# A change to a kernel

A Trainium2 kernel in raw Bass for eight cores. Each change is traced through the code before it is run; then its result is given, and at the end why.

## The inputs

From the reference program:

~~~python
kernel_name = 'mk_seq_postln_d1_jaxref_r4_e8eba2'
~~~

The reference program's inputs, by name, type and shape, before any split over the cores:

~~~text
L0_attn_x: float32 [1, 4096, 512]
L0_attn_Wq: float32 [512, 512]
L0_attn_Wk: float32 [512, 512]
L0_attn_Wv: float32 [512, 512]
L0_attn_Wg: float32 [512, 512]
L0_attn_Wp: float32 [512, 512]
L0_ffn_W_up: float32 [2048, 512]
L0_ffn_W_gate: float32 [2048, 512]
L0_ffn_W_down: float32 [512, 2048]
~~~

## The kernel

This version passes the check below. Parts that the changes do not touch are left out, as marked.

~~~python
from contextlib import ExitStack
import numpy as np
import concourse.bass as bass
import concourse.mybir as mybir
from concourse.alu_op_type import AluOpType as ALU
ACT = mybir.ActivationFunctionType
AX = mybir.AxisListType
F32 = mybir.dt.float32
F32R = mybir.dt.float32r
F16 = mybir.dt.float16
F8 = mybir.dt.float8e4
P = 128
CORES = 8
TOKENS, D, E = 4096, 512, 2048
KT = D // P
ET = E // P
OWN = TOKENS // CORES
TT = OWN // P
PREFIX = (TOKENS - OWN) // P
BLOCK_OF_CORE = (7, 5, 2, 0, 6, 4, 3, 1)
FIRST = 4
PAIRS = (PREFIX - FIRST) // 2
# ... lines 23 to 26 left out
PIECE = 1024
MATS = 3
PER_MAT = D * E // (P * PIECE)
PIECES = MATS * PER_MAT
RESIDENT = 4
SPARE = 4
# ... lines 33 to 35 left out
XO, WQ, WG, WP = 0, 2, 4, 6
# ... lines 37 to 45 left out
UP, GATE = range(2)
# ... lines 47 to 50 left out
FULL = EARLY + PLAIN + OWNED
# ... lines 52 to 56 left out
PAIRED = [use for q in range(1, PAIRS) for use in quarters(q)]
SPLIT = ([("fv", 0), ("fv", 1)] + EARLY[FIRST:] + [("fv", 2), ("fv", 3)] + PLAIN + PAIRED
         + [use for use in OWNED if use[0] != "g"])
ORDER_FULL = {use: n + 1 for n, use in enumerate(FULL)}
# ... lines 61 to 70 left out
K_A, V_B, V_A, K_B = range(4)
def product(q, name):
    return len(PRODUCTS) * (q - 1) + PRODUCTS.index(name) + 1
def quarter(q, which):
    return 4 * (q - 1) + which + 1
def added(q, which):
    return 3 * (q - 1) + (K_A, V_B, K_B).index(which) + 1
def snapshot(q, name):
    return 3 * (q - 1) + ("P1", "P6", "P5").index(name) + 1
def x_split(q):
    return 1 + 2 * q
def scaled(use):
    return use[0] in ("k", "q", "g")
def parts_of_chunk(c):
    kinds = ("fk", "fv") if c < FIRST else ("pk", "pv")
    return max(ORDER_SPLIT[kind, c] for kind in kinds)
STREAM = RESIDENT + SPARE
CODED_FROM = [STREAM + 1, STREAM + 2]
# ... lines 89 to 99 stand in the diff
CODED_FROM = {0: 3, 1: 8}
def summed(t):
    return SUM_ORDER.index(t) + 1
def coded(t):
    return CODE_ORDER.index(t) + 1
def first_load(t):
    return min(n for n, load in enumerate(LOADS) if load[0] == t)
def last_load(t):
    return max(n for n, load in enumerate(LOADS) if load[0] == t)
def earlier_in_slot(n):
    return [i for i in range(n) if LOADS[i][1] == LOADS[n][1]]
def freed_in(n):
    t = LOADS[n][0]
    uses = SUMS if last_load(t) != n else CODES
    return min((q for q in uses if t in uses[q]), default=PAIRS)
def loads_at(q):
    return [n for n in range(len(LOADS)) if earlier_in_slot(n) and freed_in(earlier_in_slot(n)[-1]) == q]
def build(nc, x_first, x_rows, x_pairs, x_own_t, x_own_rows, w_vk, w_late, w_ffn, out):
    ctx = ExitStack()
    def sem(name):
        return ctx.enter_context(nc.semaphore(name))
    def sb(name, shape, dt, where=ctx):
        return where.enter_context(nc.sbuf_tensor(name, shape, dt))
    def overlay(*lives):
        made = []
        for n, life in enumerate(lives):
            stack = ctx if n == len(lives) - 1 else ExitStack()
            made.append([sb(*buffer, stack) for buffer in life])
            if stack is not ctx:
                stack.close()
        return made
    causal = sb("causal", [P, P], F32)
    ident = sb("ident", [P, P], F32)
    ones = sb("ones", [P, P], F32)
    warm = sb("warm", [P, 1], F32)
    minus_half = sb("minus_half", [P, FIRST], F32)
    minus_one = sb("minus_one", [P, 2], F32)
    norm = sb("norm", [P, PREFIX], F32R)
    rest = sb("rest", [P, PREFIX], F32)
    ident_r = sb("ident_r", [P, P], F32R)
    ssq = sb("ssq", [P, PREFIX], F32)
    rms = sb("rms", [P, PREFIX], F32)
    ssq_own = sb("ssq_own", [P, TT], F32)
    rms_own = sb("rms_own", [P, TT], F32)
    asum = sb("asum", [P, PIECES], F32)
    msum = sb("msum", [P, MATS], F32)
    msum_all = sb("msum_all", [P, MATS], F32)
    scale = sb("scale", [P, MATS], F32)
    thr = sb("thr", [P, MATS], F32)
    nthr = sb("nthr", [P, MATS], F32)
    ffn_scale = sb("ffn_scale", [P, 6], F32)
    stats = sb("stats", [P, TT, 6], F32)
    ln = sb("ln", [P, TT, 2], F32)
    rstd = sb("rstd", [P, TT], F32)
    shift = sb("shift", [P, TT], F32)
    stats2 = sb("stats2", [P, TT + 1, 6], F32)
    ln2 = sb("ln2", [P, TT, 2], F32)
    rstd2 = sb("rstd2", [P, TT], F32)
    (raw_vk, raw_first), (_, stage_e), (codes,) = overlay(
        [("raw_vk", [P, KT, 2, D], F32), ("raw_first", [P, KT, FIRST * P], F32)],
        [("codes_first", [P, PER_MAT, PIECE], F8), ("stage_e", [P, SPARE, PIECE], F32)],
        [("codes", [P, MATS * ET, D], F8)])
# ... lines 162 to 171 stand in the diff
        [("late", [P, LATE_SLOTS, 2, D], F32)])
    (x_raw,), (rows_own,) = overlay(
        [("x_raw", [P, X_SLOTS, 2, KT, P], F32)],
        [("rows_own", [P, TT, D], F32)])
    (_, even_raw), (x_even,), (qT,) = overlay(
# ... lines 177 to 186 stand in the diff
        [("x_odd", [P, 2, 7, HALF], F32R), ("stage_s", [P, PIECE], F32)],
        [("gate_place", [P, KT, OWN], F32), ("stage_c", [P, 2, PIECE], F32)],
        [("gateT", [P, KT, OWN], F32), ("sT", [P, 2, (4 + 3 + 2 + 1) * P], F32R)])
    (u32, y32, yT, silu_u, h32), (kT, v_own), (kv_parts,) = overlay(
        [("u32", [P, TT, D], F32), ("y32", [P, TT, D], F32), ("yT", [P, 2, KT, OWN], F16), ("silu_u", [P, 2, OWN], F32),
         ("h32", [P, OWN], F32)],
# ... lines 193 to 205 stand in the diff
    def combined_raw(q):
        return odd_raw if q % 2 else even_raw
    def slot_of_piece(s):
        if s < RESIDENT:
# ... lines 210 to 216 stand in the diff
            return state[n]
        if kind == "fv":
            return work[n]
        if use in PLAIN:
            return work[PLAIN.index(use)]
        return work[(ORDER_OWN[use] + 3) % 4]
    bank_x, bank_z = work[0], work[2]
    def bank_y(q):
        return work[1] if q % 2 else work[3]
    def norm_bank(q):
        return bank_y(q)
    def slot32(use):
        return t32[:, (ORDER_SPLIT[use] - 1) % T_SLOTS, :]
    def columns(use):
        return OWN - P * use[1] if use[0] == "s" else D
    def parts_of(use, part):
        kind, n = use
        if kind == "k":
            return kT[:, part, n, :]
        if kind == "q":
            return qT[:, part, n, :]
        if kind == "v":
            return v_own[:, n, part, :]
        if kind == "s":
            return score_parts(n, part)
        return kv_parts[:, n % KV_SLOTS, kind in ("fv", "pv"), part, :]
    def score_parts(j, part):
        first = sum(OWN - P * i for i in range(j))
        return sT[:, part, first:first + OWN - P * j]
    warm_ready, ones_ready, consts_ready, fill_done = (sem(n) for n in ("warm_ready", "ones_ready", "consts_ready", "fill_done"))
    first_loaded = [sem(f"first_loaded{k}") for k in range(KT)]
# ... lines 248 to 254 stand in the diff
    product_done, snapshot_taken, quarter_added, quarter_silu = (
        sem(n) for n in ("product_done", "snapshot_taken", "quarter_added", "quarter_silu"))
    late_loaded = [sem(f"late_loaded{s}") for s in range(LATE_SLOTS)]
    rows_own_loaded = sem("rows_own_loaded")
    firsthi_ready, firstlo_ready = sem("firsthi_ready"), sem("firstlo_ready")
    whi_ready, wlo_ready, latehi_ready, latelo_ready = (sem(n) for n in ("whi_ready", "wlo_ready", "latehi_ready", "latelo_ready"))
    ssq_own_ready, ms_own_ready, rms_own_ready, row_spread, rms_row_ready = (
        sem(n) for n in ("ssq_own_ready", "ms_own_ready", "rms_own_ready", "row_spread", "rms_row_ready"))
    bank_full, bank_read, bank_scaled, function_done = (sem(n) for n in ("bank_full", "bank_read", "bank_scaled", "function_done"))
    masked, hi_ready, lo_ready = sem("masked"), sem("hi_ready"), sem("lo_ready")
    ssq_ready, rms_eps_ready, rms_ready = sem("ssq_ready"), sem("rms_eps_ready"), sem("rms_ready")
    xhi_ready, xlo_ready = sem("xhi_ready"), sem("xlo_ready")
    chunk_done, state_done = sem("chunk_done"), sem("state_done")
    abs_done, msum_ready, msum_all_ready, thr_ready = (sem(n) for n in ("abs_done", "msum_ready", "msum_all_ready", "thr_ready"))
    small, scales_ready = sem("small"), sem("scales_ready")
    below_ready, piece_coded = sem("below_ready"), sem("piece_coded")
    kvhi_ready, kvlo_ready = sem("kvhi_ready"), sem("kvlo_ready")
    o_done, gated, oghi_ready, oglo_ready = (sem(n) for n in ("o_done", "gated", "oghi_ready", "oglo_ready"))
    wp_done, u_ready, stats_ready, mean_ready, var_ready, rstd_ready, shift_ready, y_ready = (
        sem(n) for n in ("wp_done", "u_ready", "stats_ready", "mean_ready", "var_ready", "rstd_ready", "shift_ready", "y_ready"))
    yT_done, yThi_ready, yTlo_ready = sem("yT_done"), sem("yThi_ready"), sem("yTlo_ready")
    up_done, gate_done, down_done = sem("up_done"), sem("gate_done"), sem("down_done")
    silu_ready, h_ready, hhi_ready, hlo_ready = (sem(n) for n in ("silu_ready", "h_ready", "hhi_ready", "hlo_ready"))
    z_ready, stats2_ready, mean2_ready, centred, var2_ready, rstd2_ready = (
        sem(n) for n in ("z_ready", "stats2_ready", "mean2_ready", "centred", "var2_ready", "rstd2_ready"))
    out_ready, last_half_ready, out_stored = sem("out_ready"), sem("last_half_ready"), sem("out_stored")
# ... lines 281 to 291 left out
    def wait_piece(engine, n):
        engine.wait_ge(piece_loaded[LOADS[n][1]], 16 * (len(earlier_in_slot(n)) + 1))
# ... lines 294 to 297 left out
    def _(sp):
        def load_rows(n):
            if n >= X_SLOTS:
                sp.wait_ge(ssq_ready, 2 * (n - X_SLOTS) + 2)
            sp.dma_start(rows[:, n % X_SLOTS], x_rows[n]).then_inc(rows_loaded[n % X_SLOTS], 16)
        def load_x(q):
            if q >= X_SLOTS:
                sp.wait_ge(xlo_ready, max(1, 2 * (q - X_SLOTS)))
            sp.dma_start(x_raw[:, q % X_SLOTS], x_pairs[q]).then_inc(x_loaded[q % X_SLOTS], 16)
        def load_piece(n):
            t, slot = LOADS[n]
            if earlier_in_slot(n):
                before = earlier_in_slot(n)[-1]
                old = LOADS[before][0]
                if last_load(old) == before:
                    sp.wait_ge(piece_coded, coded(old))
                else:
                    sp.wait_ge(abs_done, summed(old))
            sp.dma_start(slot_of_piece(slot), w_ffn[t]).then_inc(piece_loaded[slot], 16)
        def load_late(n):
            if n >= LATE_SLOTS:
                sp.wait_ge(latelo_ready, n - LATE_SLOTS + 1)
            src = x_own_t[n - XO] if n < WQ else w_late[n - WQ]
            sp.dma_start(late[:, n % LATE_SLOTS], src).then_inc(late_loaded[n % LATE_SLOTS], 16)
        for k in range(KT):
            sp.dma_start(raw_first[:, k, :], x_first[k]).then_inc(first_loaded[k], 16)
            for n in (V_, K_):
                sp.dma_start(raw_vk[:, k, n, :], w_vk[k, n]).then_inc(vk_loaded[k][n], 16)
# ... lines 326 to 331 left out
        for n in range(RESIDENT):
            load_piece(n)
        sp.wait_ge(firstlo_ready, KT)
        for n in range(RESIDENT, RESIDENT + 2):
            load_piece(n)
# ... lines 337 to 339 left out
        sp.wait_ge(bank_full, len(EARLY))
        load_piece(STREAM)
        sp.wait_ge(traw_ready, 4)
        for n in range(RESIDENT + 2, RESIDENT + 4):
            load_piece(n)
        for q in range(PAIRS):
            if 0 < q and q + 3 < PAIRS:
                load_rows(q + 5)
            if 0 < q and q + 2 < PAIRS:
                load_x(q + 2)
            if q == PAIRS - 2:
                sp.wait_ge(xlo_ready, 2 * (PAIRS - 1))
                sp.dma_start(rows_own[:], x_own_rows).then_inc(rows_own_loaded, 16)
                sp.wait_ge(ssq_ready, PREFIX)
                for n in range(2):
                    load_late(XO + n)
            for n in loads_at(q):
                load_piece(n)
        for n in range(2):
            load_late(WQ + n)
        sp.wait_ge(product_done, product(PAIRS - 1, "P4"))
# ... lines 361 to 366 stand in the diff
            load_piece(n)
        for n in range(2):
            load_late(WP + n)
        for tt in range(TT - 1):
            sp.wait_ge(out_ready, tt + 1)
            sp.dma_start(out[tt], y32[:, tt, :]).then_inc(out_stored, 16)
        for done, half in zip(((out_ready, TT), (last_half_ready, 1)), LAST_PARTS):
            sp.wait_ge(*done)
            sp.dma_start(out[TT - 1][:, half], y32[:, TT - 1, half]).then_inc(out_stored, 16)
        sp.wait_ge(out_stored, 16 * (TT + 1))
    @block.tensor
    def _(pe):
        def passes(dst, lhs, rhs, start, stop):
            for n, (a, b) in enumerate(PARTS):
                mm = pe.matmul(dst, lhs(a), rhs(b), start=start and n == 0, stop=stop and n == 2, skip_group_check=True)
            return mm
        def free_bank(use):
            n = ORDER_OWN[use]
            if n == 0:
                pe.wait_ge(quarter_silu, quarter(PAIRS - 2, V_A))
            elif n == 1:
                pe.wait_ge(quarter_added, added(PAIRS - 1, K_A))
            elif n == 2:
                pe.wait_ge(quarter_silu, quarter(PAIRS - 1, V_A))
            elif n == 3:
                pe.wait_ge(quarter_added, added(PAIRS - 1, K_B))
            else:
                wait_bank_read(pe, OWN_RING[n - 4])
        def early(kind, n, k, parts):
            for t in range(FIRST):
# ... lines 397 to 399 left out
                if k == KT - 1 and parts[-1] == PARTS[-1]:
                    mm.then_inc(bank_full, 1)
        def project(kind, n, c):
# ... lines 403 to 408 left out
            mm.then_inc(bank_full, 1)
        def multiply(q, dst, block, other, start=True):
            for k in range(2):
                mm = passes(dst[:], lambda a: x_parts(q)[:, a, block, k * P:(k + 1) * P], lambda b: other(b, k), start and k == 0, k == 1)
# ... lines 413 to 417 left out
        def of_t(n):
            return lambda b, k: w_t[:, b, n, k, :]
# ... lines 420 to 432 left out
        def add_to_state(c, tiles=range(KT)):
# ... lines 434 to 436 left out
            for t in tiles:
                mm = passes(state[t][:], lambda a: kv_parts[:, c % KV_SLOTS, 0, a, t * P:(t + 1) * P],
                            lambda b: kv_parts[:, c % KV_SLOTS, 1, b, :], c == 0, c == PREFIX - 1)
                if c == PREFIX - 1:
                    mm.then_inc(state_done, 1)
                elif t == KT - 1:
                    mm.then_inc(chunk_done, 1)
        def pair(q):
# ... lines 445 to 450 left out
            else:
                pe.wait_ge(quarter_added, added(q - 1, K_A))
            multiply(q, bank_x, A12, k_rows(2))
            if q + 1 < PAIRS:
# ... lines 455 to 463 left out
            else:
                pe.wait_ge(quarter_added, added(q - 1, K_B))
# ... lines 466 to 472 left out
            pe.wait_ge(quarter_added, added(q, V_B))
# ... lines 474 to 476 left out
        def own_transposed(kind, weight, m, needed=None):
            free_bank((kind, m))
            for k in range(KT):
                if needed is not None and m == 0:
                    pe.wait_ge(latelo_ready, needed + k // 2 + 1)
                mm = passes(bank((kind, m))[:], lambda a: weight[:, a, k, m * P:(m + 1) * P], lambda b: x_own[:, b, k, :],
                            k == 0, k == KT - 1)
            mm.then_inc(bank_full, 1)
        def own_v(t):
            free_bank(("v", t))
            for k in range(KT):
                mm = passes(bank(("v", t))[:], lambda a: x_own[:, a, k, t * P:(t + 1) * P], lambda b: w_kv[:, V_, b, k, :],
                            k == 0, k == KT - 1)
            mm.then_inc(bank_full, 1)
        def scores(j):
            free_bank(("s", j))
            for m in range(KT):
                if j == 0:
                    pe.wait_ge(lo_ready, ORDER_SPLIT["q", m])
                mm = passes(bank(("s", j))[:, 0:OWN - P * j], lambda a: kT[:, a, m, j * P:(j + 1) * P],
                            lambda b: qT[:, b, m, j * P:OWN], m == 0, m == KT - 1)
            mm.then_inc(bank_full, 1)
        def against_state(m):
            for k in range(KT):
                passes(state[m][:], lambda a: kv[:, a, k, m * P:(m + 1) * P], lambda b: qT[:, b, k, :], k == 0, False)
        def own_values(m):
            for j in range(TT):
                if m == 0:
                    pe.wait_ge(lo_ready, ORDER_SPLIT["s", j])
                mm = passes(state[m][:, j * P:OWN], lambda a: v_own[:, j, a, m * P:(m + 1) * P],
# ... lines 507 to 509 left out
        for _ in range(WARM_UP):
            pe.matmul(state[0][:, 0:P], ones[:], ones[:], start=True, stop=True, skip_group_check=True)
# ... lines 512 to 530 left out
        project("pv", V_, b)
        add_to_state(2)
        add_to_state(3)
        for q in range(1, PAIRS):
            pair(q)
        pe.wait_ge(rms_own_ready, 1)
        free_bank(("n", 0))
        for t in range(TT):
            mm = pe.matmul(bank(("n", 0))[:, t * P:(t + 1) * P], rms_own[:, t:t + 1].broadcast_to((P, P)), ident[:], start=t == 0,
                           stop=True, skip_group_check=True)
        mm.then_inc(row_spread, 1)
        pe.wait_ge(latelo_ready, WQ)
        own_transposed("k", w_kv[:, K_], 0)
        add_to_state(PREFIX - 2)
        own_transposed("k", w_kv[:, K_], 1)
        add_to_state(PREFIX - 1)
        for m in range(2, KT):
            own_transposed("k", w_kv[:, K_], m)
# ... lines 549 to 557 stand in the diff
        for m in range(KT):
            against_state(m)
            own_values(m)
        def project_out(tt, k):
            mm = passes(work[tt][:], lambda a: ogT[:, a, k, tt * P:(tt + 1) * P], lambda b: w_out[:, b, k, :],
                        k == 0, k == KT - 1)
            if k == KT - 1:
                mm.then_inc(wp_done, 1)
        def transpose_y(tt):
            pe.wait_ge(y_ready, tt + 1)
            for k in range(KT):
                mm = pe.transpose(work[tt][:, k * P:(k + 1) * P], y32[:, tt, k * P:(k + 1) * P], ident[:])
            mm.then_inc(yT_done, 1)
        pe.wait_ge(latelo_ready, LATE)
        for k in range(KT - 1):
            pe.wait_ge(oglo_ready, k + 1)
            for tt in range(2):
# ... lines 575 to 587 left out
        def expand(t, which, first=0, last=TT - 1):
            dst, done = (state[t % 2], up_done) if which == UP else (state[2 + t % 2], gate_done)
            cols = slice(first * P, (last + 1) * P)
            for k in range(KT):
                for part in range(2):
                    mm = pe.matmul(dst[:, cols], codes[:, which * ET + t, k * P:(k + 1) * P], yT[:, part, k, cols],
# ... lines 594 to 596 left out
        def contract(t, dst, tt, cols=slice(0, D)):
            for part in range(2):
                mm = pe.matmul(dst, hT[:, part, t, tt * P:(tt + 1) * P], codes[:, 2 * ET + t, cols],
# ... lines 600 to 628 left out
                contract(t, work[tt][:], tt)
        for dst, half in zip(LAST_BANKS, LAST_PARTS):
            for t in range(ET):
                contract(t, dst[:, 0:half.stop - half.start], TT - 1, half)
    @block.scalar
    def _(act):
        def split_early(k):
            act.wait_ge(first_loaded[k], 16)
            act.activation(x_early[:, 0, k, :], raw_first[:, k, :], ACT.Copy).then_inc(firsthi_ready, 1)
            for n in (V_, K_):
                act.wait_ge(vk_loaded[k][n], 16)
                act.activation(w_kv[:, n, 0, k, :], raw_vk[:, k, n, :], ACT.Copy).then_inc(whi_ready, 1)
        def split_late(n):
            wait_late(act, n)
            ks = slice(2 * (n % 2), 2 * (n % 2) + 2)
            if n < WQ:
                act.wait_ge(piece_coded, max(coded(t) for t, slot in LOADS if slot < RESIDENT and last_load(t) == LOADS.index((t, slot))))
# ... lines 646 to 652 stand in the diff
            act.activation(dst, late[:, n % LATE_SLOTS], ACT.Copy).then_inc(latehi_ready, 1)
        def function_of(use):
            kind, n = use
            if kind == "g":
                wait_bank_read(act, use)
                act.activation(gateT[:, n, :], gateT[:, n, :], ACT.Tanh, scale=0.5).then_inc(function_done, 1)
                return
            e, cols = ORDER_SPLIT[use], columns(use)
            if scaled(use):
                wait_bank_read(act, use)
                act.activation(slot32(use), slot32(use), ACT.Silu).then_inc(function_done, 1)
                act.wait_ge(function_done, ORDER_COLUMNS[use])
            else:
                act.wait_ge(bank_full, ORDER_FULL[use])
                if e > T_SLOTS:
                    act.wait_ge(lo_ready, e - T_SLOTS)
                if kind == "s":
                    act.activation(slot32(use)[:, 0:cols], bank(use)[:, 0:cols], ACT.Copy).then_inc(bank_read, 1)
                    act.wait_ge(masked, n + 1)
                else:
                    act.wait_ge(*((rms_own_ready, 1) if kind == "v" else (rms_ready, 1 if n < FIRST else 2)))
                    norms = rms_own if kind == "v" else rms
                    act.activation(slot32(use), bank(use)[:], ACT.Silu, scale=norms[:, n:n + 1]).then_inc(bank_read, 1)
                    act.wait_ge(bank_read, ORDER_ROWS[use])
            if kind in ("pk", "pv"):
                act.wait_ge(chunk_done, n - KV_SLOTS + 1)
            elif kind == "k":
                act.wait_ge(chunk_done, PREFIX - 2)
            elif kind == "v":
                act.wait_ge(state_done, KT)
            elif kind == "q":
                act.wait_ge(product_done, product(PAIRS - 1, "P4"))
            elif kind == "s":
                act.wait_ge(piece_coded, PIECES)
            act.activation(parts_of(use, 0), slot32(use)[:, 0:cols], ACT.Copy).then_inc(hi_ready, 1)
        def silu_of(q, which):
# ... lines 689 to 694 left out
            else:
                act.wait_ge(quarter_added, added(q, which))
                src = slot32(use)
            act.activation(slot32(use), src, ACT.Silu, scale=rest[:, use[1]:use[1] + 1]).then_inc(quarter_silu, 1)
        def high_of(q, which):
# ... lines 700 to 702 left out
            act.activation(parts_of(use, 0), slot32(use), ACT.Copy).then_inc(hi_ready, 1)
        def keep(q, name, dst):
            act.wait_ge(product_done, product(q, name))
            if name == "P1" and q > 1:
                act.wait_ge(quarter_added, added(q - 1, V_B))
            elif name == "P6" and q > 1:
                act.wait_ge(quarter_added, added(q - 1, K_B))
            elif name == "P5":
                act.wait_ge(quarter_added, added(q, K_A))
            act.activation(dst[:], bank_y(q)[:], ACT.Copy).then_inc(snapshot_taken, 1)
# ... lines 713 to 717 left out
        def split_plain():
            wait_x(act, 0)
            act.activation(x_even[:, 0, 0:4, :], x_raw[:, 0].rearrange("p c k t -> p (c k t)"), ACT.Copy).then_inc(xhi_ready, 1)
        def wait_x_parts(q):
            if q == 1:
                act.wait_ge(bank_full, len(EARLY))
            elif q == 2:
                act.wait_ge(bank_full, len(EARLY) + len(PLAIN))
            else:
                act.wait_ge(product_done, product(q - 2, "P4"))
        def split_x(q):
            act.wait_ge(x_scaled, q)
            wait_x_parts(q)
            act.activation(x_parts(q)[:, 0, 0:3, :], x_raw[:, q % X_SLOTS].rearrange("p c k t -> p (c k t)")[:, 0:3 * HALF],
                           ACT.Copy).then_inc(xhi_ready, 1)
        def split_combined(q):
            act.wait_ge(combined, 4 * q)
            act.activation(x_parts(q)[:, 0, 3:7, :], combined_raw(q)[:], ACT.Copy).then_inc(xhi_ready, 1)
        def sum_piece(t):
            wait_piece(act, first_load(t))
            act.wait_ge(abs_done, summed(t) - 1)
            if summed(t) == PIECES:
                act.wait_ge(ssq_own_ready, TT)
            act.activation(magnitudes[:], slot_of_piece(LOADS[first_load(t)][1]), ACT.Abs, accum_out=asum[:, t:t + 1]).then_inc(abs_done, 1)
        def square_own(t):
            act.wait_ge(rows_own_loaded, 16)
            act.wait_ge(abs_done, PIECES - 1)
# ... lines 745 to 753 left out
        for use in SPLIT[:2]:
            function_of(use)
        square_x(0)
        for use in SPLIT[2:2 + FIRST]:
            function_of(use)
        square_x(1)
        for use in SPLIT[2 + FIRST:2 * FIRST]:
            function_of(use)
        function_of(PLAIN[0])
        function_of(PLAIN[1])
        sum_piece(SUMS[0][0])
        function_of(PLAIN[2])
        square_x(2)
        split_x(1)
        function_of(PLAIN[3])
# ... lines 769 to 771 left out
        for q in range(1, PAIRS):
            if q > 1:
                silu_of(q - 1, K_B)
            keep(q, "P1", of_p1_p5)
            if q > 1:
                high_of(q - 1, K_B)
            silu_of(q, K_A)
            high_of(q, K_A)
            if q + 2 < PAIRS:
                square_x(q + 2)
            if q + 1 < PAIRS:
# ... lines 783 to 786 left out
            keep(q, "P6", of_p6)
            if q + 1 < PAIRS:
                split_combined(q + 1)
            else:
# ... lines 791 to 793 left out
                split_late(XO)
            keep(q, "P5", of_p1_p5)
# ... lines 796 to 798 left out
            high_of(q, V_B)
            for t in SUMS[q][1:]:
                sum_piece(t)
            if q == PAIRS - 1:
                split_late(XO + 1)
            silu_of(q, V_A)
            high_of(q, V_A)
        silu_of(PAIRS - 1, K_B)
        high_of(PAIRS - 1, K_B)
        split_late(WQ)
        function_of(("k", 0))
        split_late(WQ + 1)
        for m in range(1, KT):
            function_of(("k", m))
        for n, use in enumerate(("v", t) for t in range(TT)):
            if n < 2:
                split_late(WG + n)
# ... lines 816 to 831 stand in the diff
        def norm_y(tt):
            act.wait_ge(shift_ready, tt + 1)
            act.activation(y32[:, tt, :], u32[:, tt, :], ACT.Identity, scale=rstd[:, tt:tt + 1],
                           bias=shift[:, tt:tt + 1]).then_inc(y_ready, 1)
        def high_y(tt):
            act.wait_ge(yT_done, tt + 1)
            act.activation(yT[:, 0, :, tt * P:(tt + 1) * P], work[tt][:].rearrange("p (k t) -> p k t", k=KT), ACT.Copy,
                           scale=ROW_SCALE).then_inc(yThi_ready, 1)
        for tt in range(TT):
            norm_y(tt)
            high_y(tt)
        act.wait_ge(scales_ready, 3)
        for t in range(ET):
            act.wait_ge(up_done, t + 1)
            if t >= 2:
                act.wait_ge(h_ready, t - 1)
            act.activation(silu_u[:, t % 2, :], state[t % 2][:], ACT.Silu, scale=ffn_scale[:, 0:1]).then_inc(silu_ready, 1)
            act.wait_ge(h_ready, t + 1)
            act.activation(hT[:, 0, t, :], h32[:], ACT.Copy).then_inc(hhi_ready, 1)
        last = y32[:, TT - 1, LAST_PARTS[1]]
        act.wait_ge(centred, 1)
        act.wait_ge(rstd2_ready, TT)
        act.activation(last, last, ACT.Copy, scale=rstd2[:, TT - 1:TT]).then_inc(last_half_ready, 1)
    @block.vector
    def _(dve):
        def low_early(k):
            dve.wait_ge(firsthi_ready, k + 1)
            dve.tensor_tensor(x_early[:, 1, k, :], raw_first[:, k, :], x_early[:, 0, k, :].bitcast(F32),
                              ALU.subtract).then_inc(firstlo_ready, 1)
            for n in (V_, K_):
                dve.wait_ge(whi_ready, 2 * k + n + 1)
                dve.tensor_tensor(w_kv[:, n, 1, k, :], raw_vk[:, k, n, :], w_kv[:, n, 0, k, :].bitcast(F32),
# ... lines 864 to 870 stand in the diff
        def scale_bank(use):
            kind, n = use
            dve.wait_ge(bank_full, ORDER_FULL[use])
            if kind != "g":
                dve.wait_ge(lo_ready, ORDER_SPLIT[use] - T_SLOTS)
            dve.tensor_tensor(gateT[:, n, :] if kind == "g" else slot32(use), bank(use)[:], rms_row[:],
                              ALU.mult).then_inc(bank_scaled, 1)
        def low_part(use):
            kind, n = use
            e, cols = ORDER_SPLIT[use], columns(use)
            if kind == "s":
                wait_bank_read(dve, use)
                diagonal = slot32(use)[:, 0:P]
                dve.tensor_tensor(diagonal, diagonal, causal[:], ALU.mult).then_inc(masked, 1)
            dve.wait_ge(hi_ready, e)
            dve.tensor_tensor(parts_of(use, 1), slot32(use)[:, 0:cols], parts_of(use, 0).bitcast(F32),
                              ALU.subtract).then_inc(lo_ready, 1)
# ... lines 888 to 898 left out
        def combine_x(q):
# ... lines 900 to 902 left out
            if q == 1:
                dve.wait_ge(bank_full, len(EARLY))
            elif q == 2:
                dve.wait_ge(bank_full, len(EARLY) + len(PLAIN))
# ... lines 907 to 924 left out
        def low_t(n):
            dve.wait_ge(traw_ready, 4)
            dve.wait_ge(thi_ready, n + 1)
            dve.tensor_tensor(w_t[:, 1, n], t_raw[:, n], w_t[:, 0, n].bitcast(F32), ALU.subtract).then_inc(tlo_ready, 1)
        def add_up(q, which):
            use = quarters(q)[which]
            kept, src, name = {K_A: (of_p1_p5, bank_x, "P2"), V_B: (of_p1_p5, bank_z, "P7"), K_B: (of_p6, bank_z, "P4")}[which]
            dve.wait_ge(snapshot_taken, snapshot(q, {K_A: "P1", V_B: "P5", K_B: "P6"}[which]))
            dve.wait_ge(product_done, product(q, name))
            dve.wait_ge(lo_ready, ORDER_SPLIT[use] - T_SLOTS)
            dve.tensor_tensor(slot32(use), src[:], kept[:], ALU.add).then_inc(quarter_added, 1)
        def sum_of_mat(m):
            dve.wait_ge(abs_done, max(summed(t) for t in range(PER_MAT * m, PER_MAT * (m + 1))))
            dve.tensor_reduce(msum[:, m:m + 1], asum[:, PER_MAT * m:PER_MAT * (m + 1)], AX.X, ALU.add).then_inc(msum_ready, 1)
# ... lines 939 to 945 left out
        def code_piece(t):
            m = t // PER_MAT
            n = last_load(t)
            src = slot_of_piece(LOADS[n][1])
            wait_piece(dve, n)
            dve.wait_ge(thr_ready, 2 * m + 2)
            dve.wait_ge(piece_coded, coded(t) - 1)
            dve.tensor_scalar(below[:], src, nthr[:, m:m + 1], None, ALU.is_lt).then_inc(below_ready, 1)
            dve.wait_ge(below_ready, coded(t))
            dve.scalar_tensor_tensor(out=codes[:, 2 * t:2 * t + 2, :].rearrange("p a b -> p (a b)"), in0=src, scalar=thr[:, m:m + 1],
                                     in1=below[:], op0=ALU.is_gt, op1=ALU.subtract, saturate=False).then_inc(piece_coded, 1)
# ... lines 957 to 972 left out
        for use in SPLIT[:2 * FIRST]:
            low_part(use)
        low_part(PLAIN[0])
        low_part(PLAIN[1])
# ... lines 977 to 980 left out
        low_part(PLAIN[2])
# ... lines 982 to 984 left out
        low_part(PLAIN[3])
        low_t(3)
        for q in range(1, PAIRS):
            if q > 1:
                add_up(q - 1, K_B)
                low_part(quarters(q - 1)[V_A])
                low_part(quarters(q - 1)[K_B])
            add_up(q, K_A)
            if q + 1 < PAIRS:
                scale_x(q + 1)
                combine_x(q + 1)
            low_part(quarters(q)[K_A])
            if q + 1 < PAIRS:
                low_x(q + 1)
            for m in CODED_FROM:
                if CODED_FROM[m] == q:
                    thresholds(m)
            for t in CODES.get(q, [])[:1]:
                code_piece(t)
            add_up(q, V_B)
            if q + 1 < PAIRS:
# ... lines 1006 to 1018 stand in the diff
        dve.wait_ge(abs_done, PIECES)
        dve.wait_ge(row_spread, 1)
        dve.tensor_copy(rms_row[:], bank(("n", 0))[:]).then_inc(rms_row_ready, 1)
        dve.wait_ge(rms_row_ready, 1)
# ... lines 1023 to 1054 stand in the diff
            low_late(WP + n)
        ffn_scales()
        for m in range(KT):
            dve.wait_ge(o_done, m + 1)
            dve.wait_ge(function_done, len(BY_COLUMNS))
            dve.scalar_tensor_tensor(out=t32[:, m, :], in0=gateT[:, m, :], scalar=1.0, in1=state[m][:],
                                     op0=ALU.add, op1=ALU.mult).then_inc(gated, 1)
            dve.wait_ge(oghi_ready, m + 1)
            dve.tensor_tensor(ogT[:, 1, m, :], t32[:, m, :], ogT[:, 0, m, :].bitcast(F32), ALU.subtract).then_inc(oglo_ready, 1)
        def add_residual(tt):
            dve.wait_ge(wp_done, tt + 1)
            dve.scalar_tensor_tensor(out=u32[:, tt, :], in0=work[tt][:], scalar=0.5, in1=rows_own[:, tt, :],
                                     op0=ALU.mult, op1=ALU.add).then_inc(u_ready, 1)
            dve.wait_ge(u_ready, tt + 1)
            dve.bn_stats(stats[:, tt, :], u32[:, tt, :]).then_inc(stats_ready, 1)
            dve.wait_ge(stats_ready, tt + 1)
            dve.bn_aggr(ln[:, tt, :], stats[:, tt, :]).then_inc(mean_ready, 1)
        def low_y(tt):
# ... lines 1073 to 1085 left out
        for t in range(ET):
# ... lines 1087 to 1090 left out
            dve.scalar_tensor_tensor(out=h32[:], in0=silu_u[:, t % 2, :], scalar=ffn_scale[:, 1:2], in1=state[2 + t % 2][:],
                                     op0=ALU.mult, op1=ALU.mult).then_inc(h_ready, 1)
            dve.wait_ge(hhi_ready, t + 1)
            dve.tensor_tensor(hT[:, 1, t, :], h32[:], hT[:, 0, t, :], ALU.subtract).then_inc(hlo_ready, 1)
# ... lines 1095 to 1119 left out
    def _(pool):
# ... lines 1121 to 1144 left out
        def combine_weights():
            top, bottom = ([raw_vk[:, 2 * n:2 * n + 2, which, :] for which in (K_, V_)] for n in range(2))
            pool.wait_ge(wlo_ready, 2 * KT)
            t1, t2, t3, t4 = (t_raw[:, n] for n in range(4))
# ... lines 1149 to 1157 left out
            for n in range(4):
                pool.tensor_copy(w_t[:, 0, n], t_raw[:, n]).then_inc(thi_ready, 1)
# ... lines 1160 to 1162 left out
        for q in range(2, PAIRS):
# ... lines 1164 to 1185 left out
def kernel(**inputs):
# ... lines 1187 to 1195 left out
    mats = [contraction_first(f[f"L0_ffn_W_{n}"]).reshape(P, KT, ET, P).transpose(0, 2, 1, 3).reshape(P, PER_MAT, PIECE)
            for n in ("up", "gate")] + [contraction_first(f["L0_ffn_W_down"]).reshape(P, PER_MAT, PIECE)]
# ... lines 1198 to 1201 left out
    def x_of(block):
        own = x[block * OWN:(block + 1) * OWN]
        earlier = np.zeros((PREFIX * P, D), x.dtype)
        count = block * OWN
        earlier[slice(0, count) if block >= CORES // 2 else slice(PREFIX * P - count, PREFIX * P)] = x[:count]
        first, pairs = earlier[:FIRST * P], earlier[FIRST * P:].reshape(PAIRS, 2, P, KT, P).transpose(0, 4, 1, 3, 2)
        pairs = np.stack([pairs[:, :, 0], pairs[:, :, 1, [2, 3, 0, 1]]], 2)
        return {"x_first": np.ascontiguousarray(first.T.reshape(KT, P, FIRST * P)),
                "x_rows": np.ascontiguousarray(rows_in_pairs(earlier)),
                "x_pairs": np.ascontiguousarray(pairs),
                "x_own_t": np.ascontiguousarray(own.T.reshape(KT // 2, 2, P, OWN).transpose(0, 2, 1, 3)),
# ... lines 1213 to 1218 left out
    r = run_bass_kernel_spmd(nc, in_maps, core_ids=list(range(CORES)))
    of_block = [r.results[BLOCK_OF_CORE.index(block)]["out"].reshape(OWN, D) for block in range(CORES)]
    return np.concatenate(of_block).reshape(1, TOKENS, D)
~~~

## The check

Each version is built for the chip and then run in the instruction-level simulator with its race detector on. The run must end, and the outputs must be finite and agree with the reference within bounds. A version can fail by a data race, a semaphore race, a deadlock, NaN or inf, wrong values, a read of memory that it has not written, or a refusal by the build. The simulator fills memory that was never written with NaN and refuses most reads of bytes that still belong to an earlier tile.

## Change 1, to the kernel above

~~~diff
--- before.py
+++ after.py
@@ -89,11 +89,11 @@
 LOADS = ([(t, t) for t in range(8)] + [(16, STREAM)]
          + [(8, 0), (9, 1), (10, 2), (11, 3), (14, 0), (15, 1), (12, 4), (13, 5), (8, 4), (9, 5)]
          + [(t, STREAM) for t in range(2 * PER_MAT + 1, PIECES)]
-         + [(t, STREAM + 1 + t % 2) for t in range(2 * PER_MAT, PIECES)])
+         + [(t, STREAM + 1 + t % 3) for t in range(2 * PER_MAT, PIECES)])
 SUMS = {0: [0, 1, 2, 16], 1: [3, 4, 17], 2: [5, 6, 7], 3: [18], 4: [8, 9], 5: [10, 11], 6: [14, 15, 19], 7: [12, 13], 8: [20],
         9: [21], 10: [22], 11: [23]}
-CODES = {3: [0, 1], 4: [2, 3], 5: [4, 5], 6: [6, 7], 8: [12, 13], 9: [10, 11], 10: [14, 15], 11: [8, 9]}
-LATE_CODES = list(range(2 * PER_MAT, PIECES))
+CODES = {3: [0, 1], 4: [2, 3], 5: [4, 5], 6: [6, 7], 8: [12, 13], 9: [10, 11], 10: [14, 15], 11: [8]}
+LATE_CODES = [9] + list(range(2 * PER_MAT, PIECES))
 SUM_ORDER = [t for q in range(PAIRS) for t in SUMS[q]]
 CODE_ORDER = [t for q in CODES for t in CODES[q]] + LATE_CODES
 SUMMED_IN = {0: 2, 1: 7, 2: 11}
@@ -162,10 +162,11 @@
     (w_kv,), (ogT, w_out) = overlay(
         [("w_kv", [P, 2, 2, KT, D], F32R)],
         [("ogT", [P, 2, KT, OWN], F32R), ("w_out", [P, 2, KT, D], F32R)])
-    (_, t_raw), (w_t,), (w_qg,), (hT,) = overlay(
+    (_, t_raw), (w_t,), (w_q, w_g), (kv,), (hT,) = overlay(
         [("w_t_high", [P, 4, 2, D], F32), ("t_raw", [P, 4, 2, D], F32)],
         [("w_t", [P, 2, 4, 2, D], F32R)],
-        [("w_qg", [P, 2, 2, KT, D], F32R)],
+        [("w_q", [P, 2, KT, D], F32R), ("w_g", [P, 2, KT, D], F32R)],
+        [("kv", [P, 2, KT, D], F32R)],
         [("hT", [P, 2, ET, OWN], F16)])
     (rows,), (late,) = overlay(
         [("rows", [P, X_SLOTS, 2, D], F32)],
@@ -177,10 +178,9 @@
         [("x_even_rest", [P, 10, HALF], F32), ("even_raw", [P, 4, HALF], F32)],
         [("x_even", [P, 2, 7, HALF], F32R)],
         [("qT", [P, 2, KT, OWN], F32R)])
-    (stage_r,), (x_own,), (kv,) = overlay(
+    (stage_r,), (x_own,) = overlay(
         [("stage_r", [P, RESIDENT, PIECE], F32)],
-        [("x_own", [P, 2, KT, OWN], F32R)],
-        [("kv", [P, 2, KT, D], F32R)])
+        [("x_own", [P, 2, KT, OWN], F32R)])
     (x_early,), (_, odd_raw), (x_odd, stage_s), (_, stage_c), (gateT, sT) = overlay(
         [("x_early", [P, 2, KT, FIRST * P], F32R)],
         [("x_odd_rest", [P, 10, HALF], F32), ("odd_raw", [P, 4, HALF], F32)],
@@ -193,13 +193,14 @@
         [("kT", [P, 2, KT, OWN], F32R), ("v_own", [P, TT, 2, D], F32R)],
         [("kv_parts", [P, KV_SLOTS, 2, 2, D], F32R)])
     t32 = sb("t32", [P, T_SLOTS, D], F32)
-    of_p1_p5 = sb("of_p1_p5", [P, D], F32)
-    of_p6 = sb("of_p6", [P, D], F32)
+    (of_p1_p5, of_p6), (stage_d,) = overlay(
+        [("of_p1_p5", [P, D], F32), ("of_p6", [P, D], F32)],
+        [("stage_d", [P, PIECE], F32)])
     below = sb("below", [P, PIECE], F16)
     (magnitudes,), (rms_row,) = overlay([("magnitudes", [P, PIECE], F16)], [("rms_row", [P, OWN], F32)])
     state = [ctx.enter_context(nc.psum_tensor(f"state{t}", [P, D], F32)) for t in range(4)]
     work = [ctx.enter_context(nc.psum_tensor(f"work{t}", [P, D], F32)) for t in range(4)]
-    first_late_code = last_load(LATE_CODES[0])
+    first_late_code = last_load(LATE_CODES[1])
     LAST_BANKS = (work[TT - 1], state[0])
     def x_parts(q):
         return x_odd if q % 2 else x_even
@@ -210,7 +211,9 @@
             return stage_r[:, s, :]
         if s < STREAM:
             return stage_e[:, (s - RESIDENT + 2) % SPARE, :]
-        return stage_s[:] if s == STREAM else stage_c[:, s - STREAM - 1, :]
+        if s == STREAM:
+            return stage_s[:]
+        return stage_d[:] if s == STREAM + 3 else stage_c[:, s - STREAM - 1, :]
     def bank(use):
         kind, n = use
         if kind == "fk":
@@ -248,7 +251,7 @@
     vk_loaded = [[sem(f"vk_loaded{k}_{n}") for n in range(2)] for k in range(KT)]
     x_loaded = [sem(f"x_loaded{s}") for s in range(X_SLOTS)]
     rows_loaded = [sem(f"rows_loaded{s}") for s in range(X_SLOTS)]
-    piece_loaded = [sem(f"piece_loaded{s}") for s in range(STREAM + 3)]
+    piece_loaded = [sem(f"piece_loaded{s}") for s in range(STREAM + 4)]
     traw_ready, thi_ready, tlo_ready = sem("traw_ready"), sem("thi_ready"), sem("tlo_ready")
     norm_ready, rest_ready, norms_spread, inverse_ready, ident_ready = (sem(n) for n in ("norm_ready", "rest_ready", "norms_spread", "inverse_ready", "ident_ready"))
     x_scaled, combined = sem("x_scaled"), sem("combined")
@@ -361,6 +364,8 @@
         sp.wait_ge(abs_done, PIECES)
         for n in range(2):
             load_piece(first_late_code + n)
+        sp.wait_ge(quarter_added, added(PAIRS - 1, K_B))
+        load_piece(first_late_code + 2)
         for n in range(2):
             load_late(WG + n)
         for n in loads_at(PAIRS):
@@ -549,9 +554,9 @@
         for t in range(TT):
             own_v(t)
         for m in range(KT):
-            own_transposed("q", w_qg[:, 0], m, WQ)
+            own_transposed("q", w_q, m, WQ)
         for m in range(KT):
-            own_transposed("g", w_qg[:, 1], m, WG)
+            own_transposed("g", w_g, m, WG)
         for j in range(TT):
             scores(j)
         pe.wait_ge(kvlo_ready, KT)
@@ -646,7 +651,7 @@
                 dst = x_own[:, 0, ks, :]
             elif n < WP:
                 act.wait_ge(product_done, product(PAIRS - 1, "P4"))
-                dst = w_qg[:, (n - WQ) // 2, 0, ks, :]
+                dst = (w_q if n < WG else w_g)[:, 0, ks, :]
             else:
                 act.wait_ge(bank_full, ORDER_FULL["v", TT - 1])
                 dst = w_out[:, 0, ks, :]
@@ -816,16 +821,16 @@
             function_of(use)
         for m in range(KT):
             function_of(("q", m))
+        for t in range(KT):
+            act.wait_ge(state_done, t + 1)
+            act.wait_ge(bank_full, ORDER_FULL["q", KT - 1])
+            act.activation(kv[:, 0, t, :], state[t][:], ACT.Copy).then_inc(kvhi_ready, 1)
         for m in range(KT):
             function_of(("g", m))
+        for j in range(TT):
+            function_of(("s", j))
         for n in range(2):
             split_late(WP + n)
-        for t in range(KT):
-            act.wait_ge(state_done, t + 1)
-            act.wait_ge(bank_full, ORDER_FULL["g", KT - 1])
-            act.activation(kv[:, 0, t, :], state[t][:], ACT.Copy).then_inc(kvhi_ready, 1)
-        for j in range(TT):
-            function_of(("s", j))
         for m in range(KT):
             act.wait_ge(gated, m + 1)
             act.activation(ogT[:, 0, m, :], t32[:, m, :], ACT.Copy).then_inc(oghi_ready, 1)
@@ -864,7 +869,7 @@
                                   ALU.subtract).then_inc(wlo_ready, 1)
         def low_late(n):
             ks = slice(2 * (n % 2), 2 * (n % 2) + 2)
-            dst = x_own if n < WQ else w_qg[:, (n - WQ) // 2] if n < WP else w_out
+            dst = x_own if n < WQ else w_q if n < WG else w_g if n < WP else w_out
             dve.wait_ge(latehi_ready, n + 1)
             dve.tensor_tensor(dst[:, 1, ks, :], late[:, n % LATE_SLOTS], dst[:, 0, ks, :].bitcast(F32),
                               ALU.subtract).then_inc(latelo_ready, 1)
@@ -1006,13 +1011,13 @@
                 low_combined(q + 1)
             if q == PAIRS - 1:
                 low_late(XO)
+                low_late(XO + 1)
             for t in CODES.get(q, [])[1:]:
                 code_piece(t)
             low_part(quarters(q)[V_B])
             for m in SUMMED_IN:
                 if SUMMED_IN[m] == q:
                     sum_of_mat(m)
-        low_late(XO + 1)
         add_up(PAIRS - 1, K_B)
         low_part(quarters(PAIRS - 1)[V_A])
         low_part(quarters(PAIRS - 1)[K_B])
@@ -1023,32 +1028,44 @@
         low_late(WQ)
         scale_bank(("k", 0))
         low_late(WQ + 1)
-        for m in range(1, KT):
-            scale_bank(("k", m))
-            low_part(("k", m - 1))
-        low_part(("k", KT - 1))
+        scale_bank(("k", 1))
+        low_part(("k", 0))
+        code_piece(LATE_CODES[0])
+        scale_bank(("k", 2))
+        low_part(("k", 1))
         thresholds(2)
-        code_piece(LATE_CODES[0])
-        for t in range(TT):
-            if t < 2:
-                low_late(WG + t)
-            low_part(("v", t))
-            if t >= 2:
-                code_piece(LATE_CODES[t - 1])
+        scale_bank(("k", 3))
+        low_part(("k", 2))
+        low_part(("k", 3))
+        code_piece(LATE_CODES[1])
+        low_late(WG)
+        low_part(("v", 0))
+        low_late(WG + 1)
+        low_part(("v", 1))
+        code_piece(LATE_CODES[2])
+        low_part(("v", 2))
+        code_piece(LATE_CODES[3])
+        low_part(("v", 3))
         scale_bank(("q", 0))
-        for m in range(1, KT):
-            scale_bank(("q", m))
-            low_part(("q", m - 1))
-            if m > 1:
-                code_piece(LATE_CODES[m + 1])
-        low_part(("q", KT - 1))
-        for m in range(KT):
-            scale_bank(("g", m))
-            if m < KT - 1:
-                code_piece(LATE_CODES[m + 5])
+        code_piece(LATE_CODES[4])
+        scale_bank(("q", 1))
+        low_part(("q", 0))
+        code_piece(LATE_CODES[5])
+        scale_bank(("q", 2))
+        low_part(("q", 1))
+        scale_bank(("q", 3))
+        low_part(("q", 2))
+        code_piece(LATE_CODES[6])
+        low_part(("q", 3))
+        scale_bank(("g", 0))
         for t in range(KT):
             dve.wait_ge(kvhi_ready, t + 1)
             dve.tensor_tensor(kv[:, 1, t, :], state[t][:], kv[:, 0, t, :].bitcast(F32), ALU.subtract).then_inc(kvlo_ready, 1)
+        scale_bank(("g", 1))
+        code_piece(LATE_CODES[7])
+        scale_bank(("g", 2))
+        code_piece(LATE_CODES[8])
+        scale_bank(("g", 3))
         for j in range(TT):
             low_part(("s", j))
         for n in range(2):
~~~

### Trace

1. Hunks in order.
- LOADS: the last series uses `STREAM + 1 + t % 3`. CODES drops piece 9, and LATE_CODES begins with it.
- `w_qg` becomes `w_q`, `w_g`. `kv` leaves the `stage_r`/`x_own` place and overlays `w_q`.
- `of_p1_p5`, `of_p6` are overlaid by a new `stage_d`. `slot_of_piece` sends slot STREAM+3 to it, and `piece_loaded` gets one more semaphore.
- `first_late_code` uses LATE_CODES[1].
- SP: one more wait and one more load.
- PE: `w_q`/`w_g` operands.
- ACT: the kv copies move before g, s before WP.
- DVE: `low_late(XO + 1)` moves into the last pair. The coding of late pieces is interleaved differently.

2. LOADS by number. STREAM = 4+4 = 8, and PER_MAT = 512*2048/(128*1024) = 8. Loads 0..7 are t=0..7, and load 8 is (16,8). Loads 9..18 are the ten middle entries, with (9,5) at 18. Loads 19..25 are t=17..23 in slot 8. Loads 26..33 are t=16..23 with `9 + t % 3`: 16%3=1 gives slot 10, 17%3=2 gives slot 11, 18%3=0 gives slot 9. Then 19 takes 10, 20 takes 11, 21 takes 9, 22 takes 10 and 23 takes 11. `piece_loaded` has 12 entries, so index 11 is in range.

3. Which buffers are these? `return stage_d[:] if s == STREAM + 3 else stage_c[:, s - STREAM - 1, :]`: slot 9 is stage_c[0], slot 10 is stage_c[1] and slot 11 is stage_d. LATE_CODES[1] = 16, so `first_late_code = last_load(16)` = 26. The three first loads are 26 (stage_c[1]), 27 (stage_d) and 28 (stage_c[0]).

4. Is stage_d free when load 27 is issued? SP runs `sp.wait_ge(product_done, product(PAIRS - 1, "P4"))`, `sp.wait_ge(abs_done, PIECES)`, then `load_piece(first_late_code + n)` for n=0,1. Load 27 is in this loop. `earlier_in_slot(27)` is empty, so `load_piece` adds no wait. Only afterwards comes `sp.wait_ge(quarter_added, added(PAIRS - 1, K_B))`, and it guards load 28, which goes to stage_c[0]. stage_d is 4096 bytes per partition, exactly of_p1_p5 (2048) plus of_p6 (2048).

5. Who still uses of_p6? PAIRS = (28-4)/2 = 12. DVE's `add_up(PAIRS - 1, K_B)` has kept = `of_p6`. It waits for `snapshot_taken`, for product P4 of pair 11 and for `lo_ready`, then reads `kept[:]` and increments `quarter_added`. SP's first guard is that same P4 product, so both are released together. The read does not follow from P4.

6. Could `abs_done >= PIECES` imply that read? The last piece in SUM_ORDER is 23, from SUMS[11] = [23]. The printed `for t in SUMS[q][1:]` is empty at q=11, so its call sits in left-out lines. On ACT, the first instruction that waits for the K_B sum is `silu_of(PAIRS - 1, K_B)` after the loop, and the printed lines following it hold no `sum_piece`. The call must therefore be inside the loop or earlier. Its waits are the piece, the previous abs and `ssq_own_ready`, and `square_own` waits for rows_own and abs_done. None names quarter_added of pair 11 K_B. DVE waits for abs_done PIECES only after K_B, an order in the wrong direction. Nothing holds DMA 27 behind the DVE read of of_p6. On DVE, low_late(XO+1), code_piece and low_part stand before K_B, so the read can be quite late.

7. The other half, of_p1_p5: `add_up(11, V_B)` reads it, and PE has `pe.wait_ge(quarter_added, added(q, V_B))` late in the pair. The multiplies behind it are left out. If P4 lies there, this half is ordered. It does not rescue of_p6.

8. Is there a deadlock from `low_late(XO + 1)` in pair 11? ACT reaches `split_late(XO + 1)` after high_of V_B and the sums. Its silu of V_B needs `add_up(11, V_B)`, which DVE issues earlier. Its piece_coded bound is the largest of coded(10), (11), (14) and (15), which is 14 from CODES[10], coded a pair earlier. No printed wait points forward.

9. Late coding: piece 9 is in slot 5 (load 18), ready long before, and coded(9) = 16 follows coded(8) = 15. Loads 29..33 have predecessors in slots 10, 11, 9, 10, 11, and their `freed_in` is PAIRS, so `loads_at(PAIRS)` issues them behind piece_coded of 16..20. DVE codes in LATE_CODES order, all nine before the s parts, which matches `piece_coded, PIECES`. thresholds(2) stands before LATE_CODES[1], and piece 9 uses the older thresholds(1).

10. kv over w_q: both are 2*4*512*4 = 16384 bytes. ACT's copy waits for `bank_full` of ("q", 3), so PE has finished reading w_q, since its matmuls complete in order. w_g lies 16384 bytes further on and stays intact for g. PE writes `state` again only after `kvlo_ready, KT`, so the state reads are ordered.

11. ACT kv before g, and DVE g0 then kv subtracts then g1: ACT kv needs only q and state_done, and DVE needs kvhi. PE's g banks need reads of earlier uses. scale_bank of g writes gateT, which covers gate_place's 8192 bytes and not stage_c, so pieces still staged there are unharmed. WP after s on ACT matches DVE, where low_late(WP) follows the s parts.

12. Weighing: the reordered tail closes on its waits. The slot formula does not. Piece 17 lands in stage_d under a guard that covers neither `of_p6` nor its last reader, while the guard meant for it precedes a load into stage_c. This missing order exists on every schedule, so a race detector should report the DMA write against the DVE read. Wrong values would be only a secondary effect. The forecast is a data race.

Verdict before the run: it fails with a data race (chance of passing: 5 in 100).

### Result

The version failed with a data race.

~~~text
RaceCondition: Single-core race (core 0)
WRITE(stage_d) without proper synchronization with prior op READ(of_p6) which is DVE instruction #226, but this WRITE is only synchronized with DVE instructions through #223. The current op is SDMA packets on HWDGE queue of SP (qSPDynamicHW) engines 0,1,2,3,4,5,6,7,8,9,10,11,12,13,14,15 (#70 on engine 0).
Prior Instruction I-3869 : DVE TensorTensor wait:S[lo_ready]>=52 out=[dt.float32@t32_set+1536:[[2048, 128], [1, 512]]] in=[dt.float32@work2_set:[[512, 128], [1, 512]], dt.float32@of_p6_set:[[512, 128], [1, 512]]] op=AluOpType.add  update:S[quarter_added]++1
Current Instruction I-170 :  SP DMACopy out=[dt.float32@stage_d_set:[[1024, 128], [1, 1024]]] in=[dt.float32@w_ffn_set+2228224:[[1024, 128], [1, 1024]]] queue=qSPDynamicHW mode=Copy oob_is_err=True cce_op=AluOpType.bypass single_packet=False ant_dge_precooked=True  update:S[piece_loaded11]+=16
~~~

## Trying a fix

Steps 4 to 6 found this fault: `piece_loaded11` is slot 11, so the DMA into `stage_d` is load 27, while `t % 3` gives load 28 the guard meant for it. A repair must put piece 18 there; counting from `2 * PER_MAT` does so and keeps pieces 16 and 17 early in `stage_c`.

~~~diff
--- before.py
+++ after.py
@@ -90,5 +90,5 @@
          + [(8, 0), (9, 1), (10, 2), (11, 3), (14, 0), (15, 1), (12, 4), (13, 5), (8, 4), (9, 5)]
          + [(t, STREAM) for t in range(2 * PER_MAT + 1, PIECES)]
-         + [(t, STREAM + 1 + t % 3) for t in range(2 * PER_MAT, PIECES)])
+         + [(t, STREAM + 1 + (t - 2 * PER_MAT) % 3) for t in range(2 * PER_MAT, PIECES)])
 SUMS = {0: [0, 1, 2, 16], 1: [3, 4, 17], 2: [5, 6, 7], 3: [18], 4: [8, 9], 5: [10, 11], 6: [14, 15, 19], 7: [12, 13], 8: [20],
         9: [21], 10: [22], 11: [23]}
~~~

Pieces 16, 17 and 18 now take slots 9, 10 and 11. Only load 28 first writes `stage_d`, after `quarter_added` reaches 33, which also follows the V_B read of `of_p1_p5`. Loads 29 to 33 still wait for pieces 16 to 20, and the per-slot counts follow `LOADS`. The risk left is a fault in the reordered tail that this race hid; its printed waits close, so a pass is likely. Chance of passing: 88 in 100.

The patched version passed the check.

The pass confirms that the race on `of_p6` is gone and that nothing behind it fails this check; the patched version was not run on a chip. The patch cures the fault: each slot gets the load for which SP's waits were written. It adds no wait and gives up no part of the change. The repair did not have to put piece 18 in slot 11: with `t % 3` kept, moving the guard above the loop would also order the read, but it would hold back load 26 too, which goes only to `stage_c`.

## Why change 1 failed

The deciding rule is the detector's, as its message states it: a write over bytes that an earlier buffer still holds must be ordered after the last read of those bytes through that buffer. Before the change, `of_p1_p5` and `of_p6` had bytes of their own. A chip could be harmed too: by the Trainium skill's page "DMA: Bandwidth & Descriptors", DMA engines wait on no semaphore themselves, so only a wait of SP could hold this DMA back (not run).

The trace in hindsight. The forecast was right, and by the real cause; steps 2 to 6 decided it. Recounting the loads, slots, `coded` values and byte sizes bears them out. Step 6 rested partly on left-out lines of `silu_of`, `square_own` and the place of the last `sum_piece`; the message settles that `abs_done` gives no order up to DVE instruction #226. One sentence of step 6 is false: DVE does not wait for `abs_done` to reach `PIECES` only after the K_B sum. `SUMMED_IN` names pair 11 for matrix 2, and `summed(23)` is 24, so `sum_of_mat(2)` already waits for all 24 counts before `add_up(PAIRS - 1, K_B)`. This strengthens the conclusion: the K_B read comes after those counts, so a wait for them cannot order the DMA after the read. Step 7 left the `of_p1_p5` half open. The message names only `of_p6`, but its "through #223" covers that half: in the printed DVE order four instructions stand between `add_up(11, V_B)` and the K_B sum, #226, so the V_B sum is #221. The patched version's pass supports steps 8 to 11 for the simulator, as only the slot numbers of the late loads in step 9 differ there.

To carry over. When a staging ring gains a slot that overlays live buffers, compute the slot of each first load from the real starting index, and check that the wait guarding the overlaid bytes stands before the load that lands there.
